# A change to a kernel

A Trainium2 kernel in raw Bass for eight cores. Each change is traced through the code before it is run; then its result is given, and at the end why.

## The inputs

From the reference program:

~~~python
kernel_name = 'mk_conv_preact_d2_conv_nchw256_r2_b7f186'
~~~

The reference program's inputs, by name, type and shape, before any split over the cores:

~~~text
x: float32 [16, 128, 56, 56]
L0_conv_ke_w: float32 [128, 16, 3, 3]
L0_conv_ke_g: float32 [128]
L0_conv_ke_b: float32 [128]
L0_conv_em1_w: float32 [64, 128, 1, 1]
L0_conv_em1_g: float32 [64]
L0_conv_em1_b: float32 [64]
L0_conv_em2_w: float32 [144, 32, 1, 1]
L0_conv_em2_bias: float32 [144]
L0_conv_gn_g: float32 [144]
L0_conv_gn_b: float32 [144]
L0_conv_c1_w: float32 [128, 64, 1, 1]
L0_conv_c1_g: float32 [128]
L0_conv_c1_b: float32 [128]
L0_conv_bn_g: float32 [128]
L0_conv_bn_b: float32 [128]
L0_conv_se1_w: float32 [64, 128, 1, 1]
L0_conv_se1_bias: float32 [64]
L0_conv_se_g: float32 [64]
L0_conv_se_b: float32 [64]
L0_conv_se2_w: float32 [256, 64, 1, 1]
L0_conv_se2_bias: float32 [256]
L1_conv_offset_w: float32 [18, 128, 3, 3]
L1_conv_offset_b: float32 [18]
L1_conv_deform_w: float32 [128, 128, 3, 3]
L1_conv_gn_gamma: float32 [128]
L1_conv_gn_beta: float32 [128]
~~~

## The kernel

This version passes the check below. Parts that the changes do not touch are left out, as marked.

~~~python
from contextlib import ExitStack
from itertools import groupby
import numpy as np
import concourse.bass as bass
from concourse import mybir
from concourse.alu_op_type import AluOpType as ALU
ACT = mybir.ActivationFunctionType
F32 = mybir.dt.float32
F32R = mybir.dt.float32r
BF16 = mybir.dt.bfloat16
I32 = mybir.dt.int32
C = 128
CORES = 8
IMAGES = 2
HW = 56
PIX = HW * HW
PADW = HW + 2
TAPS = 9
ROWS = 8
CHUNKS = HW // ROWS
CPX = ROWS * HW
EPS = 1e-5
BN_SCALE = float(np.float32(1.0) / np.sqrt(np.float32(1.0 + EPS)))
HID = 64
SP = 8
# ... lines 26 to 29 left out
TILES = (HW - WIN) // TSTEP + 1
EDGE = WIN - REACH - 1
SRC = WIN * WIN
START = [0] + [EDGE + TSTEP * i for i in range(TILES - 2)] + [HW - EDGE]
SIZE = [EDGE] + [TSTEP] * (TILES - 2) + [EDGE]
ORDER = list(range(TILES - 2)) + [TILES - 1, TILES - 2]
AXES = 2
OFFCH = AXES * TAPS
REP = 32
CROWS = 5
OFFK = 3 * REP + CROWS
OFF_ROUNDS = ((0, 1, 2, 3), (4, 5, 6))
QUARTER = 32
QUARTERS = C // QUARTER
COLS = 3
STAGED = COLS * QUARTER
# ... lines 46 to 49 left out
SLOW_SRC = SLOW_ROWS * HW
# ... lines 51 to 82 left out
        rows = range(START[ORDER[s]], START[ORDER[s]] + SIZE[ORDER[s]])
# ... lines 84 to 107 left out
def hats_at(g, t):
# ... lines 109 to 111 left out
    first = [q] if q % (TILES * TAPS) == 0 else []
    return first + ([q + 1] if (q + 1) % (TILES * TAPS) else [])
# ... lines 114 to 124 stand in the diff
    out = []
    if c < CHUNKS:
        out += [("ke", n, c, row) for row in range(COLS)] + [("k", n, c), ("c1", n, c), ("v", n, c)]
# ... lines 128 to 136 left out
def work_order():
    ke = lambda n, c: [("ke", n, c, row) for row in range(COLS)] + [("k", n, c)]
    c1 = lambda n, c: [("c1", n, c), ("v", n, c)]
    em1 = lambda n, c: [("em1", n, c), ("h", n, c)]
    em2 = lambda n, c: [("em2", n, c), ("w_stats", n, c)]
    tap = lambda n, c, *ps: [("tap", n, c, p) for p in ps]
    out = [("x_stats", 0), ("x_mean", 0), ("x_scale", 0), ("x_norm", 0), ("x_stats", 1), ("x_mean", 1), ("x_scale", 1),
           ("keep_clock", 10)]
    for c in range(CHUNKS + 2):
        turn = part_b_pieces(0, c)
        if c == 0:
            turn += [*em1(0, 0), ("keep_clock", 8)]
        elif c == 1:
# ... lines 150 to 158 stand in the diff
        rest += ke(1, s)[:1] if conv else []
        rest += [("w_stats", 1, s - 3)] if s >= 3 else []
        rest += ke(1, s)[1:2] if conv else []
# ... lines 162 to 169 left out
    for u in range(CHUNKS * TAPS):
# ... lines 171 to 174 left out
        while rest and spent * (CHUNKS - 1) * TAPS <= u * total:
            spent += cost.get(rest[0][0], 0)
# ... lines 177 to 187 stand in the diff
        early += [("y_relu", 1, c - 1)] if c else []
    steps = len(OFF_ROUNDS) * TAPS
    for u in range(steps):
# ... lines 191 to 200 stand in the diff
    def at(s, t, *stages):
        beside.setdefault((s, t), []).extend(stages)
# ... lines 203 to 244 left out
ORDER_OF_WORK = work_order()
ORDER_PLACE = {stage: i for i, stage in enumerate(ORDER_OF_WORK)}
SMALLS = ("x_mean", "w_mean", "rows", "hidden", "logits", "x1_mean", "d_mean", "far")
SMALL = {stage: i for i, stage in enumerate(stage for stage in ORDER_OF_WORK if stage[0] in SMALLS)}
ROOTS = ("x_scale", "w_scale", "x1_scale", "d_scale")
ROOT = {stage: i for i, stage in enumerate(stage for stage in ORDER_OF_WORK if stage[0] in ROOTS)}
def bank_uses():
    places, latest, taken, held = {}, {}, {}, set()
    beside_deform = [0]
    def take(use, *banks):
        before = []
        for b in banks:
            if latest.get(b) is not None and latest[b] not in before:
                before.append(latest[b])
            latest[b] = use
            taken[b] = len(places)
        places[use] = banks, before
# ... lines 262 to 264 left out
    def ring(use):
# ... lines 266 to 268 left out
        take(use, b)
        return b
# ... lines 271 to 277 stand in the diff
            take(("c1", *at), 2 if at[0] == 0 else 4)
        elif stage == "em1":
# ... lines 280 to 308 left out
BANKS = bank_uses()
class Steps:
    def __init__(self, sem, per):
        self.sem, self.per = sem, per
    def value(self, image, k):
        return image * self.per + k
def build(nc, dram):
    x_d, out_d = dram["x"], dram["out"]
    ctx = ExitStack()
    with ctx:
        def sb(name, shape, dt=F32, scope=ctx):
            return scope.enter_context(nc.sbuf_tensor(name, shape, dt))
        def sem(name, per=0):
            s = ctx.enter_context(nc.semaphore(name))
            return Steps(s, per)
        ident = sb("ident", [C, C])
        pair_avg = sb("pair_avg", [C, C])
        gsel = sb("gsel_sb", [C, C])
        ones = sb("ones_sb", [C, C])
# ... lines 328 to 334 left out
        inv_hi = sb("inv_hi", [C, TAPS, C], F32R)
        inv_lo = sb("inv_lo", [C, TAPS, C], F32R)
# ... lines 337 to 341 left out
        gn3 = sb("gn3", [C, 3, TAPS])
# ... lines 343 to 350 left out
        y_im = sb("y_im", [C, PIX])
# ... lines 352 to 357 left out
        st = sb("st", [C, CHUNKS, 6])
# ... lines 359 to 370 left out
        gw = sb("gw", [C, 3, TAPS])
        sums = sb("sums", [C, 2, IMAGES, CHUNKS])
        gap = sb("gap", [C, 4])
        att = sb("att", [C, 8])
# ... lines 375 to 385 left out
        S = sb("S", [C, s_edge + s_mid])
# ... lines 387 to 390 left out
        x_of = x_0, x_1
        xp_of = xp_0, xp
        vp_of = vp_0, vp
        h_of = h_0, h_im
        k_of = d_im, k_im
        y_of = xp_0[:].rearrange("p h w -> p (h w)")[:, 0:PIX], y_im
# ... lines 397 to 402 left out
        parts_of = (parts_view(d_im[:, 0:3 * CPX]), parts_view(y_im[:, PIX // 2:PIX // 2 + 3 * CPX]))
        rests_of = tuple(ap.rearrange("p (r q) -> p r q", r=rounds)
# ... lines 405 to 411 stand in the diff
        slow_g = S[0:SLOW_SRC, 0:SLOW_CHUNKS * C].rearrange("p (u c) -> p u c", c=C)
        slow_S = gT[0:SLOW_SRC].rearrange("p j c -> p (j c)")[:, 0:2 * CPX].rearrange("p (a q) -> p a q", a=2)
        pair = [ctx.enter_context(nc.psum_tensor(f"pair{i}", [C, 2, 512], F32)) for i in range(4)]
        bank = [pair[i // 2][:, i % 2, :] for i in range(8)]
        small = bank[7]
# ... lines 417 to 419 left out
        x_in = [[sem(f"x_in_{n}_{i}") for i in range(2)] for n in range(IMAGES)]
        coords_in = sem("coords_in")
        out_stored = sem("out_stored")
        pool_set = sem("pool_set")
        vecs_set = sem("vecs_set")
# ... lines 425 to 434 stand in the diff
        x_moments_ready = sem("x_moments_ready")
        x1_moments_ready = sem("x1_moments_ready")
# ... lines 437 to 452 left out
        h_read = sem("h_read", CHUNKS)
        h_ready = sem("h_ready", CHUNKS)
# ... lines 455 to 472 stand in the diff
        off_rest = sem("off_rest", rounds)
        off_mid = sem("off_mid", rounds)
        off_ready = sem("off_ready", rounds)
# ... lines 476 to 511 left out
            return im[:, t // 3 + c * ROWS:t // 3 + c * ROWS + ROWS, t % 3:t % 3 + HW]
        def chunk(im, c, n=C):
# ... lines 514 to 524 stand in the diff
            assert SIZE[b] == TSTEP or at == 0
            return S[0:SRC, at:at + TAPS * SIZE[b] * HW].rearrange("p (t r w) -> p t r w", t=TAPS, w=HW)
# ... lines 527 to 533 left out
        def part_of(i, p):
            rows = SIZE[band_of(i)]
# ... lines 536 to 551 left out
        def of(n, i):
            first = n % IMAGES * 4 + i
# ... lines 554 to 559 left out
        assert STAGED <= C and NORM_ROWS * NORM_PIECES == HW
        def slow_small(m):
# ... lines 562 to 574 stand in the diff
            def load_x(n):
                for i, (lo, hi) in enumerate(((0, HALF * CPX), (HALF * CPX, PIX))):
                    sp.dma_start(x_of[n][:, lo:hi], x_d[n][:, lo:hi]).then_inc(x_in[n][i].sem, 16)
# ... lines 578 to 633 left out
        def _(pool):
# ... lines 635 to 640 left out
            def root(n, i, kind):
                pool.wait_ge(gn_var.sem, i + 1)
                pool.tensor_tensor(rstd[:, of(n, kind)], var[:, of(n, kind)], half_neg[:], ALU.pow
                                   ).then_inc(gn_rstd.sem, 1)
# ... lines 645 to 658 stand in the diff
                if s == 0 and k == 0:
                    pool.wait_ge(xp1_ready.sem, xp1_ready.value(d + 1, 0))
# ... lines 661 to 664 left out
                for j in range(len(group(k))):
                    last = pool.tensor_copy(
                        win[:, w % 2, j * SRC:(j + 1) * SRC].rearrange("p (r w) -> p r w", w=WIN),
                        xp1_of[d][:, y:y + WIN, x + TSTEP * j:x + TSTEP * j + WIN])
                last.then_inc(win_copied.sem, 1)
            def clear_offsets(n):
# ... lines 671 to 691 stand in the diff
                    offsets_split(pool, pool, *at, parts_of[at[0]], rests_of[at[0]])
                elif stage_name == "r_clear":
# ... lines 694 to 718 left out
        def _(act):
            act.wait_ge(pool_set.sem, N_POOL)
            nc.scalar.activation(idle[:, 0:1], half_neg[:], ACT.Relu)
            def normalise_x(n):
                act.wait_ge(xp_scale.sem, n + 1)
                for rows in (slice(0, FIRST_ROWS[n]), slice(FIRST_ROWS[n], HW)):
                    nc.scalar.activation(inner(xp_of[n])[:, rows, :], rows3(x_of[n][:])[:, rows, :], ACT.Identity,
                                         scale=rstd[:, of(n, GN_X)], bias=shift[:, of(n, 0)]
# ... lines 727 to 732 stand in the diff
                                     ).then_inc(xp1_ready.sem, 1)
            def k_relu(n, c):
# ... lines 735 to 738 left out
                nc.scalar.activation(chunk(k_of[n], c), bank[BANKS["ke", n, c][0][0]][:, 0:CPX], ACT.Relu, scale=bns[:, 0:1],
                                     bias=vec("ke_b"), accum_out=sums[:, 0, n, c:c + 1]).then_inc(k_ready.sem, 1)
            def v_scale(n, c):
# ... lines 742 to 747 stand in the diff
                z = bank[BANKS["em1", n, c][0][0]][:, 0:CPX]
                nc.scalar.activation(chunk(h_of[n], c), z, ACT.Relu, scale=bns[:, 2:3], bias=vec("em1_b"))
                if u >= 2:
                    act.wait_ge(h_ready.sem, u - 1)
# ... lines 752 to 760 stand in the diff
                nc.scalar.activation(chunk(y_of[n], i), chunk(y_of[n], i), ACT.Copy, scale=att[:, 0:1]).then_inc(y_scaled.sem, 1)
            def offsets_first(n, i, place, parts):
                rows = len(OFF_ROUNDS[i]) * REP
# ... lines 764 to 769 stand in the diff
                n = SIZE[b] * SIZE[j]
                act.wait_ge(slot_mm.sem, SLOT["sample", i, k] + 1)
                src = bank[BANKS["sample", i, k][0][0]][:, 0:nt * n].rearrange("p (t q) -> p t q", t=nt)
                at = SIZE[b] * START[j]
                nc.scalar.activation(samples_of(i)[:, t0:t0 + nt, at:at + n], src, ACT.Copy,
                                     scale=1.0 if i < ACT_CUTS else -1.0).then_inc(slot_read.sem, 1)
            def read_conv(i, p):
                b = band_of(i)
                _, n, rows = part_of(i, p)
                got = bank[BANKS["conv", i, p][0][0]][:, 0:n]
                to = rows3(d_of[i // TILES])[:, START[b]:START[b] + rows, :]
# ... lines 781 to 814 left out
            def exponentials(n):
                act.wait_ge(logit_ready.sem, n + 1)
                nc.scalar.activation(att[:, 4:6], att[:, 2:4], ACT.Exp).then_inc(exp_ready.sem, 1)
# ... lines 818 to 821 left out
            for stage_name, *at in ORDER_OF_WORK:
# ... lines 823 to 825 left out
                    k_relu(*at)
                elif stage_name == "v":
# ... lines 828 to 837 stand in the diff
                    normalise_x1(at[0], x_of[at[0]], xp1_of[at[0]])
                elif stage_name == "off_split":
# ... lines 840 to 874 left out
        def _(dve):
# ... lines 876 to 885 left out
            def chain(steps, image, first=0):
                count = [first]
                def link(ins):
                    count[0] += 1
                    ins.then_inc(steps.sem, 1)
                    dve.wait_ge(steps.sem, steps.value(image, count[0]))
                return link
# ... lines 893 to 921 left out
            def h_low(n, c):
                u = n * CHUNKS + c
                dve.wait_ge(h_read.sem, u + 1)
                rest = chunk(h_of[n], c)[HID:C]
                nc.vector.tensor_tensor(rest, h_full[:, u % 2, :], rest, ALU.subtract).then_inc(h_ready.sem, 1)
            def w_stats(n, c):
# ... lines 928 to 930 left out
                nc.vector.bn_stats(st2[:, c, :], bank[second][last_tap, 0:CPX]).then_inc(em2_read.sem, 1)
            def w_moments(n):
# ... lines 933 to 940 left out
                nc.vector.tensor_tensor(mvw2[:, 2:3], mvw2[:, 0:1], mvw2[:, 0:1], ALU.mult).then_inc(w_moments_ready.sem, 1)
            def w_var(n):
                group_var(chain(w_chain, n, 2), n, SMALL["w_mean", n], ROOT["w_scale", n], GN_W)
            def w_scale(n):
                link = chain(w_chain, n, 4)
                j = ROOT["w_scale", n]
                gs, _ = norm_small(j)
                dve.wait_ge(gn_rstd.sem, j + 1)
# ... lines 949 to 973 stand in the diff
                    dve.wait_ge(v_ready.sem, v_ready.value(n, CHUNKS))
# ... lines 975 to 997 stand in the diff
                nc.vector.tensor_reduce(gap[:, 0:1], sums[:, 0, n, :], AX, ALU.add)
                link(nc.vector.tensor_reduce(gap[:, 1:2], sums[:, 1, n, :], AX, ALU.add))
                nc.vector.tensor_scalar(gap[:, 2:3], gap[:, 0:1], gap[:, 1:2], 1.0 / PIX, ALU.add, ALU.mult
                                        ).then_inc(gap_ready.sem, 1)
            def attention_hidden(n):
                i = SMALL["hidden", n]
                dve.wait_ge(small_mm.sem, i + 1)
                nc.vector.tensor_scalar(se_t[:, 0:1], small[0:HID, 0:1], vec("se1_bias", HID), bns[0:HID, 4:5],
                                        ALU.add, ALU.mult).then_inc(small_read.sem, 1)
                dve.wait_ge(small_read.sem, i + 1)
                nc.vector.tensor_scalar(se_t[:, 1:2], se_t[:, 0:1], vec("se_b", HID), 0.0, ALU.add, ALU.max
                                        ).then_inc(t_ready.sem, 1)
            def attention_logits(n):
# ... lines 1011 to 1014 left out
                nc.vector.tensor_tensor(att[:, 0:2], small[:, 0:2], vecs[:, b0:b0 + 2], ALU.add).then_inc(small_read.sem, 1)
                dve.wait_ge(small_read.sem, i + 1)
# ... lines 1017 to 1019 left out
            def attention_weights(n):
                link = chain(att_chain, n, 2)
# ... lines 1022 to 1024 left out
                link(nc.vector.tensor_scalar(att[:, 0:2], att[:, 4:6], att[:, 7:8], None, ALU.mult))
            def x1_sum(n, i):
# ... lines 1027 to 1041 stand in the diff
                gs, _ = norm_small(j)
                group_var(chain(x1_chain, n, 2), n, i, j, GN_X1)
                dve.wait_ge(gn_rstd.sem, j + 1)
                nc.vector.tensor_scalar(shift[:, of(n, 1)], gs[:, 0:1], rstd[:, of(n, GN_X1)], -1.0, ALU.mult, ALU.mult
# ... lines 1046 to 1051 stand in the diff
            def offsets_rest(n, i, place, parts, rests):
                rows = len(OFF_ROUNDS[i]) * REP
                dve.wait_ge(off_hi.sem, off_hi.value(n, i + 1))
                nc.vector.scalar_tensor_tensor(rests[0:rows, i, :], place[0:rows, 0:CPX], vec("offset_b", rows), parts[0:rows, 0, i, :],
                                               ALU.add, ALU.subtract).then_inc(off_rest.sem, 1)
            def offsets_reach(n, i, parts):
                rows = len(OFF_ROUNDS[i]) * REP
# ... lines 1059 to 1061 left out
            def far_most():
# ... lines 1063 to 1067 left out
            def far_flag():
                i = SMALL["far",]
                dve.wait_ge(small_mm.sem, i + 1)
                nc.vector.tensor_copy(flag_f[:], small[0:1, 0:1]).then_inc(small_read.sem, 1)
# ... lines 1072 to 1116 left out
            def d_norm(n, i, j):
                link = chain(d_chain, n, 1)
# ... lines 1119 to 1123 left out
                nc.vector.tensor_tensor(shift[:, of(n, 3)], vec("gn_beta"), tmp, ALU.subtract).then_inc(d_scale.sem, 1)
            def final_sum(n, i):
# ... lines 1126 to 1140 stand in the diff
                    normalise_x1(at[0], x_of[at[0]], xp1_of[at[0]])
                elif stage_name == "x1_scale":
                    x1_scale(*at, SMALL["x1_mean", at[0]], ROOT[here])
# ... lines 1144 to 1150 stand in the diff
                    d_norm(*at, SMALL["d_mean", at[0]], ROOT[here])
                elif stage_name == "finish" and at[0] == IMAGES - 1:
                    final_sum(*at)
            dve.wait_ge(flag_set.sem, 1)
            with dve.If(dve.value_load(flag_i[0:1, 0:1], min_val=0, max_val=C) > 0):
                for m in range(IMAGES):
# ... lines 1157 to 1169 left out
                    for c in range(CHUNKS):
# ... lines 1171 to 1184 left out
                        nc.vector.bn_stats(std[:, c, :], bank[5][:, 0:CPX]).then_inc(slow_stats.sem, 1)
# ... lines 1186 to 1189 left out
        def _(pe):
            mm = nc.tensor.matmul
            def bank_free(*use):
                for kind, *at in BANKS[use][1]:
                    if kind in SMALLS:
                        pe.wait_ge(small_read.sem, SMALL[(kind, *at)] + 1)
                    elif kind == "ke":
                        pe.wait_ge(k_ready.sem, k_ready.value(at[0], at[1] + 1))
                    elif kind == "c1":
                        pe.wait_ge(v_ready.sem, v_ready.value(at[0], at[1] + 1))
                    elif kind == "em1":
                        pe.wait_ge(h_read.sem, h_read.value(at[0], at[1] + 1))
                    elif kind == "em2":
# ... lines 1203 to 1208 stand in the diff
                        pe.wait_ge(p_ready.sem, at[0] + 1)
                    elif kind == "sources":
                        pe.wait_ge(win_read.sem, at[0] + 1)
                    else:
                        pe.wait_ge(slot_read.sem, SLOT[(kind, *at)] + 1)
            def keep_clock(times):
                for _ in range(times):
                    mm(bank[0][:, 0:C], pair_avg[:], pair_avg[:], start=True, stop=True)
            def group_mean(kind, ready, image):
                pe.wait_ge(ready.sem, image + 1)
                mm(small[:, 0:3], pair_avg[:], mv[:, kind, :], start=True, stop=True).then_inc(small_mm.sem, 1)
            def kernel_mean(n):
                pe.wait_ge(w_moments_ready.sem, n + 1)
                mm(small[:, 0:3], gsel[:], mvw[:], start=True, stop=False)
# ... lines 1223 to 1229 stand in the diff
                    bank_free("ke", n, c)
                g = next(i for i, cs in enumerate(KE_GROUPS[n]) if c in cs)
# ... lines 1232 to 1234 left out
                place = bank[BANKS["ke", n, c][0][0]]
                for i in range(QUARTERS):
                    seen = stage[KE_BUFFER[n][g]][:, i, :].rearrange("p (h w) -> p h w", w=PADW)[:, top:top + ROWS, 0:HW]
                    last = mm(place[i * QUARTER:(i + 1) * QUARTER, 0:CPX], ke_w[:, i, row, :], seen,
                              start=row == 0, stop=row == COLS - 1)
                if row == COLS - 1:
                    last.then_inc(ke_mm.sem, 1)
            def c1(n, c):
                bank_free("c1", n, c)
                pe.wait_ge(xp_ready.sem, xp_ready.value(n + 1, 0))
                mm(bank[BANKS["c1", n, c][0][0]][:, 0:CPX], c1_w[:], shifted(xp_of[n], 4, c), start=True, stop=True
                   ).then_inc(c1_mm.sem, 1)
            def em1(n, c):
                bank_free("em1", n, c)
                pe.wait_ge(k_ready.sem, k_ready.value(n, c + 1))
                o = bank[BANKS["em1", n, c][0][0]][:, 0:CPX]
                mm(o, em1_w[:, 0, :], shifted(xp_of[n], 4, c), start=True, stop=False)
                mm(o, em1_w[:, 1, :], chunk(k_of[n], c), start=False, stop=True).then_inc(em1_mm.sem, 1)
            def em2(n, c):
                bank_free("em2", n, c)
                pe.wait_ge(h_ready.sem, h_ready.value(n, c + 1))
                first, second = BANKS["em2", n, c][0]
                for o, cols in ((bank[first][:, 0:CPX], slice(0, C)), (bank[second][last_tap, 0:CPX], slice(C, None))):
                    mm(o, em2_hi[:, cols], chunk(h_of[n], c), start=True, stop=False)
                    last = mm(o, em2_lo[:, cols], chunk(h_of[n], c), start=False, stop=True)
                last.then_inc(em2_mm.sem, 1)
# ... lines 1261 to 1268 stand in the diff
                mm(place, inv_lo[:, TAP_ORDER[p], :], chunk(h_of[n], c), start=False, stop=True).then_inc(we_mm.sem, 1)
            def attention_hidden(n):
                pe.wait_ge(gap_ready.sem, n + 1)
                mm(small[0:HID, 0:1], se1_w[:], gap[:, 2:3], start=True, stop=True).then_inc(small_mm.sem, 1)
            def attention_logits(n):
# ... lines 1274 to 1279 stand in the diff
                for j, c in enumerate(OFF_ROUNDS[i]):
                    last = mm(place[j * REP:(j + 1) * REP, 0:CPX], off_w[:, t, :], shifted(x, t, c),
                              start=t == 0, stop=t == TAPS - 1)
                if t == TAPS - 1:
                    last.then_inc(off_mm.sem, 1)
# ... lines 1285 to 1315 left out
            def step(g, t):
# ... lines 1317 to 1336 left out
                    convolution(*share)
                if g < BANDS and t in WIN_AT:
# ... lines 1339 to 1345 stand in the diff
            for stage_name, *at in ORDER_OF_WORK:
                if (stage_name, *at) == ("off", 0, 0, 0):
# ... lines 1348 to 1414 left out
        first = g * per % QUARTER
# ... lines 1416 to 1418 left out
    em1 = np.zeros((C, 2, HID), f)
# ... lines 1420 to 1496 left out
~~~

## The check

Each version is built for the chip and then run in the instruction-level simulator with its race detector on. The run must end, and the outputs must be finite and agree with the reference within bounds. A version can fail by a data race, a semaphore race, a deadlock, NaN or inf, wrong values, a read of memory that it has not written, or a refusal by the build. The simulator fills memory that was never written with NaN and refuses most reads of bytes that still belong to an earlier tile. The race detector takes semaphore waits and drains, with what follows from them, as order. Queue order serves between TensorE's matmuls and transposes, except in the row-tile case below; on another engine it does not order a compute instruction's write after an earlier compute instruction's read, whatever the distance. It also counts as data races, when nothing orders them, two engines on one PSUM bank and 32-partition quadrant, reads included; two matmuls from different row tiles of one tiling mode into one bank and quadrant; and two Pool instructions in which different Q7 cores both read or both write the same 16 partitions, the cores being counted from each operand's start partition. A wait on an engine's compute instruction covers its earlier compute instructions. Most reads of SBUF or PSUM bytes last written under another tensor's name are refused, padding included.

## Change 1, to the kernel above

~~~diff
--- before.py
+++ after.py
@@ -114,11 +114,23 @@
 RING, CONV_WORK = ring_uses()
 SLOT = {use: i for i, use in enumerate(use for step in RING for at in step for use in at)}
 TAP_ORDER = (0, 5, 6, 7, 8, 1, 2, 3, 4)
-PAIR_FIRST, PAIR_SECOND = (1, 3), (2, 4)
-PAIR_ADDED = (3, 5)
-ADDS = TAPS - 1 - len(PAIR_FIRST)
-EARLY = 3
+PAIRS, LAST_PAIRS = ((1, 2, 3), (3, 4, 5)), ((1, 2, 3), (3, 4, 5), (5, 6, 7), (7, 8, 8))
+ADDS = TAPS - 1 - len(PAIRS)
+IMAGE_ADDS = (CHUNKS - 1) * ADDS + TAPS - 1 - len(LAST_PAIRS)
+IMAGE_PAIRS = (CHUNKS - 1) * len(PAIRS) + len(LAST_PAIRS)
+def pairs_of(c):
+    return LAST_PAIRS if c == CHUNKS - 1 else PAIRS
+def second_of(c, p):
+    return next((j for j, pair in enumerate(pairs_of(c)) if pair[1] == p), None)
+def added_at(c):
+    pairs = {first: at for first, _, at in pairs_of(c)}
+    return [(p, pairs.get(p, p)) for p in range(1, TAPS) if second_of(c, p) is None]
+def sums_to(c):
+    return min((c + 1) * ADDS, IMAGE_ADDS)
+EARLY = 4
 BESIDE_OFF = 3
+ROW_BANKS = ((7, 3, 6), (7, 6, 7))
+BY_PE = (1, 3, 5)
 FINISH = CHUNKS
 ACT_CUTS = CHUNKS - EARLY
 def part_b_pieces(n, c):
@@ -150,9 +162,9 @@
             turn = [stage for stage in turn if stage[0] not in ("em1", "h")] + [("x_norm", 1)]
         out += turn
     k = ke(1, 0) + ke(1, 1)
-    out += [("w_moments", 0), *k[0:4], ("w_mean", 0), ("w_var", 0), ("w_scale", 0), ("diag", 0, 0), *c1(1, 0), *k[4:6]]
-    out += [("rows", 0, 0), ("diag", 0, 1), ("weights", 0, 0), *k[6:8], ("rows", 0, 1), ("diag", 0, 2), ("weights", 0, 1)]
-    out += [*c1(1, 1), ("rows", 0, 2), ("weights", 0, 2), *em1(1, 0), ("h_low", 1, 0)]
+    out += [("w_moments", 0), *k[0:4], ("w_mean", 0), ("w_var", 0), ("w_scale", 0), *[("diag", 0, p) for p in range(3)]]
+    out += [*c1(1, 0), *k[4:6], *[("rows", 0, p) for p in range(3)], ("weights", 0, 0), ("weights", 0, 1), ("w_low", 0, 0)]
+    out += [("weights", 0, 2), ("w_low", 0, 1), ("w_low", 0, 2), *k[6:8], *c1(1, 1), *em1(1, 0), ("h_low", 1, 0)]
     rest = []
     for s in range(2, CHUNKS + 2):
         conv, mixed = s < CHUNKS, s <= CHUNKS
@@ -177,11 +189,14 @@
             out += [rest.pop(0)]
     out += [*rest, ("w_stats", 1, CHUNKS - 1)]
     out += [("w_moments", 1), ("w_mean", 1), ("y_relu", 0, CHUNKS - 1), ("gap", 0), ("w_var", 1), ("hidden", 0), ("w_scale", 1)]
-    out += [("logits", 0), ("exp", 0), ("att", 0), ("keep_clock", 30)]
-    out += [("x1_sum", 0, i) for i in range(CHUNKS + 2)]
-    out += [("x1_moments", 0), ("x1_mean", 0), ("keep_clock", 18), ("x1_scale", 0)]
+    out += [("logits", 0), ("exp", 0), ("att", 0), ("keep_clock", 8), ("x1_diag", 0)]
+    out += [("x1_mm", 0, c) for c in BY_PE]
+    for c in range(0, CHUNKS, 2):
+        out += [("x1_dve", 0, c)]
+        out += [("x1_dve", 0, c - 1)] if c else []
+    out += [("x1_moments", 0), ("x1_mean", 0), ("keep_clock", 14), ("x1_scale", 0)]
     out += [("x1_norm", 0, i) for i in range(NORM_PIECES)]
-    out += [("r_clear", 0), ("diag", 1, 0), ("diag", 1, 1), ("diag", 1, 2)]
+    out += [("r_clear", 0), *[("diag", 1, p) for p in range(3)]]
     early = []
     for c in range(EARLY):
         early += tap(1, c, *range(TAPS))
@@ -191,10 +206,11 @@
         i, t = divmod(u, TAPS)
         out += [("off", 0, i, t)]
         if u < BESIDE_OFF:
-            out += [("rows", 1, u), ("weights", 1, u)]
-        else:
-            beside_off = steps - BESIDE_OFF
-            out += early[(u - BESIDE_OFF) * len(early) // beside_off:(u + 1 - BESIDE_OFF) * len(early) // beside_off]
+            out += [("rows", 1, u), ("weights", 1, u), ("w_low", 1, u)]
+        elif u % 2:
+            beside_off = (steps - BESIDE_OFF + 1) // 2
+            v = (u - BESIDE_OFF) // 2
+            out += early[v * len(early) // beside_off:(v + 1) * len(early) // beside_off]
         if t == TAPS - 1:
             out += [("off_split", 0, i)]
     beside = {}
@@ -271,7 +287,9 @@
     step = None
     for stage, *at in ORDER_OF_WORK:
         if stage in SMALLS:
-            take((stage, *at), 7)
+            take((stage, *at), ROW_BANKS[at[0]][at[1]] if stage == "rows" else 7)
+        elif stage == "x1_mm":
+            take((stage, *at), BY_PE.index(at[1]))
         elif stage == "ke" and at[2] == 0:
             take(("ke", *at[:2]), at[1] % 2 if at[0] == 0 else 0)
         elif stage == "c1":
@@ -405,7 +423,7 @@
                          for ap in (d_im[:, 3 * CPX:(3 + rounds) * CPX], k_im[:, 0:rounds * CPX]))
         h_full = y_im[HID:C, 0:2 * CPX].rearrange("p (t q) -> p t q", t=2)
         diag = y_im[:, 2 * CPX:2 * CPX + TAPS * C].rearrange("p (t c) -> p t c", t=TAPS)
-        w_full = y_im[:, 2 * CPX + TAPS * C:2 * CPX + (TAPS + 3) * C].rearrange("p (t c) -> p t c", t=3)
+        w_full = y_im[:, 2 * CPX + TAPS * C:2 * CPX + (TAPS + 6) * C].rearrange("p (b t c) -> p b t c", b=2, t=3)
         slow_x = sampled[:, s_edge:s_edge + CPX]
         slow_y = sampled[:, s_edge + CPX:s_edge + 3 * CPX].rearrange("p (a q) -> p a q", a=2)
         slow_samp = sampled[:, 0:s_edge].rearrange("p (t q) -> p t q", t=TAPS)
@@ -425,10 +443,10 @@
         small_mm = sem("small_mm")
         small_read = sem("small_read")
         x_chain = sem("x_chain", 4)
-        w_chain = sem("w_chain", 7)
+        w_chain = sem("w_chain", 6)
         x1_chain = sem("x1_chain", 4)
-        y_scaled = sem("y_scaled", CHUNKS)
-        x1_part = sem("x1_part", CHUNKS)
+        y_scaled = sem("y_scaled")
+        x1_part = sem("x1_part")
         d_chain = sem("d_chain", 5)
         att_chain = sem("att_chain", 5)
         far_chain = sem("far_chain")
@@ -455,18 +473,23 @@
         em2_mm = sem("em2_mm", CHUNKS)
         em2_read = sem("em2_read", CHUNKS)
         diag_ready = sem("diag_ready", 3)
+        gw_ready = sem("gw_ready")
         w_first = sem("w_first", 3)
         w_ready = sem("w_ready", 3)
         we_mm = sem("we_mm", CHUNKS * TAPS)
         prod_ready = sem("prod_ready", CHUNKS * TAPS)
-        pair_ready = sem("pair_ready", CHUNKS * len(PAIR_ADDED))
-        added = sem("added", CHUNKS * ADDS)
+        pair_ready = sem("pair_ready", IMAGE_PAIRS)
+        added = sem("added", IMAGE_ADDS)
         y_ready = sem("y_ready", CHUNKS)
         gap_ready = sem("gap_ready", 1)
         t_ready = sem("t_ready", 1)
         logit_ready = sem("logit_ready", 1)
         exp_ready = sem("exp_ready", 1)
-        x1_ready = sem("x1_ready", CHUNKS)
+        x1_ready = sem("x1_ready")
+        x1_half = sem("x1_half")
+        x1_mm = sem("x1_mm")
+        x1_kept = sem("x1_kept")
+        att_diag = sem("att_diag")
         r_cleared = sem("r_cleared", 1)
         off_mm = sem("off_mm", rounds)
         off_hi = sem("off_hi", rounds)
@@ -514,11 +537,11 @@
             return im[0:n, c * CPX:(c + 1) * CPX]
         def rows3(ap):
             return ap.rearrange("p (r w) -> p r w", w=HW)
-        PROD_SLOTS = CHUNKS - len(PAIR_ADDED)
+        PROD_SLOTS = CHUNKS - len(PAIRS)
         def prod(n, i):
             return shifted(prod_of[n], 4, i)
-        def add_of(p):
-            return PAIR_FIRST.index(p) if p in PAIR_FIRST else p - 3
+        def add_of(c, p):
+            return [product for product, _ in added_at(c)].index(p)
         def s_of(g):
             b = band_of(g)
             at = 0 if g % 2 == 0 else s_edge
@@ -562,13 +585,16 @@
             return len(SMALL) + 2 * m
         def slow_root(m):
             return len(ROOT) + 2 * m
+        def offsets_third(engine, ops, n, i, parts, rests):
+            rows = len(OFF_ROUNDS[i]) * REP
+            second, third, rest = parts[0:rows, 1, i, :], parts[0:rows, 2, i, :], rests[0:rows, i, :]
+            engine.wait_ge(off_mid.sem, off_mid.value(n, i + 1))
+            ops.tensor_tensor(third, rest, second, ALU.subtract).then_inc(off_ready.sem, 1)
         def offsets_split(engine, ops, n, i, parts, rests):
             rows = len(OFF_ROUNDS[i]) * REP
-            second, third, rest = parts[0:rows, 1, i, :], parts[0:rows, 2, i, :], rests[0:rows, i, :]
             engine.wait_ge(off_rest.sem, off_rest.value(n, i + 1))
-            ops.tensor_copy(second, rest).then_inc(off_mid.sem, 1)
-            engine.wait_ge(off_mid.sem, off_mid.value(n, i + 1))
-            ops.tensor_tensor(third, rest, second, ALU.subtract).then_inc(off_ready.sem, 1)
+            ops.tensor_copy(parts[0:rows, 1, i, :], rests[0:rows, i, :]).then_inc(off_mid.sem, 1)
+            offsets_third(engine, ops, n, i, parts, rests)
         block = ctx.enter_context(nc.Block())
         @block.sync
         def _(sp):
@@ -645,14 +671,22 @@
             def take_wait(i):
                 pool.tensor_tensor(idle[:, i % 4:i % 4 + 1], half_neg[:], half_neg[:], ALU.mult)
             def add(n, c, j):
-                if j < len(PAIR_ADDED):
-                    pool.wait_ge(pair_ready.sem, pair_ready.value(n, c * len(PAIR_ADDED) + j + 1))
+                if j < len(pairs_of(c)):
+                    pool.wait_ge(pair_ready.sem, pair_ready.value(n, c * len(PAIRS) + j + 1))
                 else:
-                    pool.wait_ge(prod_ready.sem, prod_ready.value(n, c * TAPS + j + 4))
+                    pool.wait_ge(prod_ready.sem, prod_ready.value(n, c * TAPS + added_at(c)[j][0] + 1))
                 if j:
                     pool.wait_ge(added.sem, added.value(n, c * ADDS + j))
                 y = rows3(chunk(y_of[n], c))
                 pool.tensor_tensor(y, y, prod(n, (c * ADDS + j) % PROD_SLOTS), ALU.add).then_inc(added.sem, 1)
+            def h_low(n, c, sums):
+                u = n * CHUNKS + c
+                pool.wait_ge(h_read.sem, u + 1)
+                if sums:
+                    pool.wait_ge(added.sem, sums)
+                rest = chunk(h_of[n], c)[HID:C]
+                pool.tensor_tensor(rest, h_full[:, u % 2, :], rest, ALU.subtract).then_inc(h_ready.sem, 1)
+                pool.wait_ge(h_ready.sem, u + 1)
             def windows(g, k):
                 w = WIN_GROUPS * g + k
                 d, s = divmod(g, TILES)
@@ -671,21 +705,24 @@
                 pool.wait_ge(xp1_ready.sem, xp1_ready.value(n + 1, 0))
                 pool.memset(R_of[n][0:3 * REP, :], 0.0).then_inc(r_cleared.sem, 1)
             def x1_first(n, i):
-                pool.wait_ge(y_scaled.sem, y_scaled.value(n, i + 1))
+                pool.wait_ge(y_scaled.sem, i + 1)
                 pool.tensor_tensor(chunk(x_of[n], i), chunk(x_of[n], i), chunk(y_of[n], i), ALU.add).then_inc(x1_part.sem, 1)
             def final_sum(n, i, d, x):
                 pool.wait_ge(d_ready.sem, d_ready.value(n, i + 1))
                 pool.tensor_tensor(chunk(d, i), chunk(d, i), chunk(x, i), ALU.add).then_inc(y2_ready.sem, 1)
+            sums = 0
             kinds = {"x_scale": GN_X, "w_scale": GN_W, "x1_scale": GN_X1, "d_scale": GN_D}
             for stage_name, *at in ORDER_OF_WORK:
                 if stage_name in kinds:
                     root(at[0], ROOT[(stage_name, *at)], kinds[stage_name])
                 elif stage_name == "tap":
                     n, c, p = at
-                    if p in PAIR_ADDED:
-                        add(n, c, PAIR_ADDED.index(p))
-                    if p >= PAIR_ADDED[-1]:
-                        add(n, c, add_of(p))
+                    for j, (_, turn) in enumerate(added_at(c)):
+                        if turn == p:
+                            add(n, c, j)
+                            sums += 1
+                elif stage_name == "h_low" and at[0]:
+                    h_low(*at, sums)
                 elif stage_name == "x1_sum" and at[1] < CHUNKS:
                     x1_first(*at)
                 elif stage_name == "off_split" and at[0]:
@@ -727,6 +764,8 @@
                                          ).then_inc(xp_ready.sem, 1)
             def normalise_x1(n, x, to):
                 act.wait_ge(xp1_scale.sem, n + 1)
+                if n == 0:
+                    act.wait_ge(x1_kept.sem, len(BY_PE))
                 r = slice(0, NORM_ROWS)
                 nc.scalar.activation(inner(to)[:, r, :], rows3(x[:])[:, r, :], ACT.Identity,
                                      scale=rstd[:, of(n, GN_X1)], bias=shift[:, of(n, 1)]
@@ -742,6 +781,15 @@
                 act.wait_ge(c1_mm.sem, c1_mm.value(n, c + 1))
                 nc.scalar.activation(shifted(vp_of[n], 4, c), rows3(bank[BANKS["c1", n, c][0][0]][:, 0:CPX]), ACT.Identity,
                                      scale=bns[:, 1:2], bias=vec("c1_b")).then_inc(v_ready.sem, 1)
+            def w_diag(n, part):
+                if part == 0:
+                    act.wait_ge(gw_ready.sem, n + 1)
+                for t in range(3 * part, 3 * part + 3):
+                    last = nc.scalar.activation(diag[:, t, :], ident[:], ACT.Copy, scale=gw[:, 0, t:t + 1])
+                last.then_inc(diag_ready.sem, 1)
+            def weights_high(n, part):
+                act.wait_ge(small_read.sem, SMALL["rows", n, part] + 1)
+                nc.scalar.activation(inv_hi[:, 3 * part:3 * part + 3, :], w_full[:, part % 2], ACT.Copy).then_inc(w_first.sem, 1)
             def h_relu(n, c):
                 u = n * CHUNKS + c
                 act.wait_ge(em1_mm.sem, u + 1)
@@ -752,9 +800,17 @@
                 nc.scalar.activation(h_full[:, u % 2, :], z[HID:C], ACT.Relu, scale=bns[HID:C, 2:3],
                                      bias=vec("em1_b")[HID:C]).then_inc(h_read.sem, 1)
             def y_relu(n, c):
-                act.wait_ge(added.sem, added.value(n, (c + 1) * ADDS))
+                act.wait_ge(added.sem, added.value(n, sums_to(c)))
                 nc.scalar.activation(chunk(y_of[n], c), chunk(y_of[n], c), ACT.Relu, scale=bns[:, 3:4],
                                      bias=vec("bn_b"), accum_out=sums[:, 1, n, c:c + 1]).then_inc(y_ready.sem, 1)
+            def x1_diag(n):
+                act.wait_ge(att_chain.sem, att_chain.value(n + 1, 0))
+                for j in range(2):
+                    nc.scalar.activation(diag[:, j, :], ident[:], ACT.Copy, scale=att[:, j:j + 1]).then_inc(att_diag.sem, 1)
+            def x1_keep(n, c):
+                i = BY_PE.index(c)
+                act.wait_ge(x1_mm.sem, i + 1)
+                nc.scalar.activation(chunk(x_of[n], c), bank[BANKS["x1_mm", n, c][0][0]][:, 0:CPX], ACT.Copy).then_inc(x1_kept.sem, 1)
             def y_scale(n, i):
                 if i == 0:
                     act.wait_ge(att_chain.sem, att_chain.value(n + 1, 0))
@@ -764,6 +820,9 @@
                 act.wait_ge(off_mm.sem, off_mm.value(n, i + 1))
                 nc.scalar.activation(parts[0:rows, 0, i, :], place[0:rows, 0:CPX], ACT.Identity,
                                      bias=vec("offset_b", rows)).then_inc(off_hi.sem, 1)
+                if n == 0:
+                    act.wait_ge(off_rest.sem, off_rest.value(n, i + 1))
+                    nc.scalar.activation(parts[0:rows, 1, i, :], rests_of[0][0:rows, i, :], ACT.Copy).then_inc(off_mid.sem, 1)
             def read_sample(i, k):
                 b = band_of(i)
                 j, t0, nt = pieces(SIZE[b])[k]
@@ -828,10 +887,18 @@
                     v_scale(*at)
                 elif stage_name == "h":
                     h_relu(*at)
+                elif stage_name == "diag":
+                    w_diag(*at)
+                elif stage_name == "weights":
+                    weights_high(*at)
                 elif stage_name == "y_relu":
                     y_relu(*at)
                 elif stage_name == "exp":
                     exponentials(*at)
+                elif stage_name == "x1_diag":
+                    x1_diag(*at)
+                elif stage_name == "x1_mm":
+                    x1_keep(*at)
                 elif stage_name == "x1_sum" and at[1] < CHUNKS:
                     y_scale(*at)
                 elif stage_name == "x1_norm" and at[1] == 0:
@@ -949,25 +1016,24 @@
                 nc.vector.tensor_scalar(gw[:, 0, :], gn3[:, 0, :], rstd[:, of(n, GN_W)], None, ALU.mult)
                 link(nc.vector.tensor_scalar(gw[:, 2, :], gn3[:, 2, :], gs[:, 0:1], None, ALU.subtract))
                 link(nc.vector.tensor_tensor(gw[:, 2, :], gw[:, 2, :], gw[:, 0, :], ALU.mult))
-                link(nc.vector.tensor_tensor(gw[:, 1, :], gw[:, 2, :], gn3[:, 1, :], ALU.add))
-            def w_diag(n, part):
-                for t in range(3 * part, 3 * part + 3):
-                    last = nc.vector.tensor_scalar(diag[:, t, :], ident[:], gw[:, 0, t:t + 1], None, ALU.mult)
-                last.then_inc(diag_ready.sem, 1)
+                nc.vector.tensor_tensor(gw[:, 1, :], gw[:, 2, :], gn3[:, 1, :], ALU.add).then_inc(gw_ready.sem, 1)
             def weights(n, part):
+                i = SMALL["rows", n, part]
                 taps = slice(3 * part, 3 * part + 3)
-                i = SMALL["rows", n, part]
+                rows = bank[BANKS["rows", n, part][0][0]]
                 dve.wait_ge(small_mm.sem, i + 1)
-                if n or part:
-                    dve.wait_ge(w_ready.sem, w_ready.value(n, part))
+                if n or part >= 2:
+                    dve.wait_ge(w_ready.sem, w_ready.value(n, part - 1))
                 nc.vector.tensor_tensor(
-                    w_full.rearrange("p t (g s) -> p t g s", s=SP), small[:, 0:3 * C].rearrange("p (t g s) -> p t g s", t=3, s=SP),
+                    w_full[:, part % 2].rearrange("p t (g s) -> p t g s", s=SP),
+                    rows[:, 0:3 * C].rearrange("p (t g s) -> p t g s", t=3, s=SP),
                     em2_w[:].rearrange("p (t g) -> p t g", t=TAPS)[:, taps, :].unsqueeze(3).broadcast_to([C, 3, KGROUPS, SP]),
                     ALU.mult).then_inc(small_read.sem, 1)
-                dve.wait_ge(small_read.sem, i + 1)
-                nc.vector.tensor_copy(inv_hi[:, taps, :], w_full).then_inc(w_first.sem, 1)
+            def weights_low(n, part):
+                taps = slice(3 * part, 3 * part + 3)
                 dve.wait_ge(w_first.sem, w_first.value(n, part + 1))
-                nc.vector.tensor_tensor(inv_lo[:, taps, :], w_full, inv_hi[:, taps, :], ALU.subtract).then_inc(w_ready.sem, 1)
+                nc.vector.tensor_tensor(inv_lo[:, taps, :], w_full[:, part % 2], inv_hi[:, taps, :], ALU.subtract
+                                        ).then_inc(w_ready.sem, 1)
             def tap(n, c, p):
                 t, u = TAP_ORDER[p], c * TAPS + p
                 if u == 0:
@@ -975,23 +1041,25 @@
                 dve.wait_ge(we_mm.sem, we_mm.value(n, u + 1))
                 if p == 0:
                     to = rows3(chunk(y_of[n], c))
-                elif p in PAIR_SECOND:
-                    if c:
-                        dve.wait_ge(pair_ready.sem, pair_ready.value(n, (c - 1) * len(PAIR_ADDED) + PAIR_SECOND.index(p) + 1))
-                    to = prod(n, PROD_SLOTS + PAIR_SECOND.index(p))
+                elif second_of(c, p) is not None:
+                    pairs_before = c * len(PAIRS) + second_of(c, p)
+                    if pairs_before >= len(PAIRS):
+                        dve.wait_ge(pair_ready.sem, pair_ready.value(n, pairs_before - len(PAIRS) + 1))
+                    to = prod(n, PROD_SLOTS + pairs_before % len(PAIRS))
                 else:
-                    i = c * ADDS + add_of(p)
+                    i = c * ADDS + add_of(c, p)
                     if i >= PROD_SLOTS:
                         dve.wait_ge(added.sem, added.value(n, i - PROD_SLOTS + 1))
                     to = prod(n, i % PROD_SLOTS)
                 place = bank[BANKS["tap", n, u][0][0]]
                 nc.vector.scalar_tensor_tensor(to, rows3(place[:, 0:CPX]), gw[:, 1, t:t + 1],
                                                shifted(vp_of[n], t, c), ALU.add, ALU.mult).then_inc(prod_ready.sem, 1)
-                if p in PAIR_ADDED:
-                    j = PAIR_ADDED.index(p)
-                    dve.wait_ge(prod_ready.sem, prod_ready.value(n, c * TAPS + PAIR_SECOND[j] + 1))
-                    first = prod(n, (c * ADDS + j) % PROD_SLOTS)
-                    nc.vector.tensor_tensor(first, first, prod(n, PROD_SLOTS + j), ALU.add).then_inc(pair_ready.sem, 1)
+                for j, (first, second, turn) in enumerate(pairs_of(c)):
+                    if turn == p:
+                        dve.wait_ge(prod_ready.sem, prod_ready.value(n, c * TAPS + second + 1))
+                        sum_to = prod(n, (c * ADDS + add_of(c, first)) % PROD_SLOTS)
+                        nc.vector.tensor_tensor(sum_to, sum_to, prod(n, PROD_SLOTS + j % len(PAIRS)), ALU.add
+                                                ).then_inc(pair_ready.sem, 1)
             def attention_gap(n):
                 link = chain(att_chain, n)
                 dve.wait_ge(y_ready.sem, y_ready.value(n, CHUNKS))
@@ -1027,15 +1095,31 @@
                 x = x_of[n]
                 if 1 <= i <= CHUNKS:
                     c = i - 1
-                    dve.wait_ge(x1_part.sem, x1_part.value(n, c + 1))
+                    dve.wait_ge(x1_part.sem, c + 1)
                     nc.vector.scalar_tensor_tensor(chunk(x, c), chunk(k_of[n], c), att[:, 1:2], chunk(x, c), ALU.mult, ALU.add
                                                    ).then_inc(x1_ready.sem, 1)
                 if i >= 2:
                     c = i - 2
-                    dve.wait_ge(x1_ready.sem, x1_ready.value(n, c + 1))
+                    dve.wait_ge(x1_ready.sem, CHUNKS - len(BY_PE) + c + 1)
                     last = nc.vector.bn_stats(st[:, c, :], chunk(x, c))
                     if c == CHUNKS - 1:
                         chain(x1_chain, n)(last)
+            def x1_dve(c):
+                x = x_of[0]
+                if c in BY_PE:
+                    dve.wait_ge(x1_mm.sem, BY_PE.index(c) + 1)
+                    last = nc.vector.bn_stats(st[:, c, :], bank[BANKS["x1_mm", 0, c][0][0]][:, 0:CPX])
+                else:
+                    i = c // 2
+                    nc.vector.scalar_tensor_tensor(chunk(x, c), chunk(y_of[0], c), att[:, 0:1], chunk(x, c), ALU.mult, ALU.add
+                                                   ).then_inc(x1_half.sem, 1)
+                    dve.wait_ge(x1_half.sem, i + 1)
+                    nc.vector.scalar_tensor_tensor(chunk(x, c), chunk(k_of[0], c), att[:, 1:2], chunk(x, c), ALU.mult, ALU.add
+                                                   ).then_inc(x1_ready.sem, 1)
+                    dve.wait_ge(x1_ready.sem, i + 1)
+                    last = nc.vector.bn_stats(st[:, c, :], chunk(x, c))
+                if c == BY_PE[-1]:
+                    chain(x1_chain, 0)(last)
             def x1_moments(n):
                 moments(chain(x1_chain, n, 1), st[:], MV_X1, x1_moments_ready)
             def x1_scale(n, i, j):
@@ -1046,6 +1130,8 @@
                                         ).then_inc(xp1_scale.sem, 1)
             def normalise_x1(n, x, to):
                 dve.wait_ge(xp1_scale.sem, n + 1)
+                if n == 0:
+                    dve.wait_ge(x1_kept.sem, len(BY_PE))
                 r = slice(NORM_ROWS, HW)
                 nc.vector.tensor_scalar(inner(to)[:, r, :], rows3(x[:])[:, r, :], rstd[:, of(n, GN_X1)], shift[:, of(n, 1)],
                                         ALU.mult, ALU.add).then_inc(xp1_ready.sem, 1)
@@ -1126,15 +1212,17 @@
                 d = d_of[n]
                 dve.wait_ge(d_ready.sem, d_ready.value(n, i + 1))
                 nc.vector.tensor_tensor(chunk(d, i), chunk(d, i), chunk(x_of[n], i), ALU.add).then_inc(y2_ready.sem, 1)
-            stages = {"x_stats": x_stats, "x_scale": x_scale, "h_low": h_low, "w_stats": w_stats,
-                      "w_moments": w_moments, "w_var": w_var, "w_scale": w_scale, "diag": w_diag, "weights": weights, "tap": tap,
+            stages = {"x_stats": x_stats, "x_scale": x_scale, "w_stats": w_stats,
+                      "w_moments": w_moments, "w_var": w_var, "w_scale": w_scale, "weights": weights, "w_low": weights_low, "tap": tap,
                       "gap": attention_gap, "hidden": attention_hidden, "logits": attention_logits,
-                      "att": attention_weights, "x1_sum": x1_sum, "x1_moments": x1_moments, "far_most": far_most, "far_flag": far_flag,
+                      "att": attention_weights, "x1_sum": x1_sum, "x1_dve": lambda n, c: x1_dve(c), "x1_moments": x1_moments, "far_most": far_most, "far_flag": far_flag,
                       "step": step, "d_moments": d_moments}
             for stage_name, *at in ORDER_OF_WORK:
                 here = (stage_name, *at)
                 if stage_name in stages:
                     stages[stage_name](*at)
+                elif stage_name == "h_low" and at[0] == 0:
+                    h_low(*at)
                 elif here == ("x_norm", 0):
                     prepare()
                 elif stage_name == "x1_norm" and at[1]:
@@ -1144,7 +1232,7 @@
                 elif stage_name == "off_split":
                     offsets_rest(*at, bank[BANKS[("off", *at)][0][0]], parts_of[at[0]], rests_of[at[0]])
                     if at[0] == 0:
-                        offsets_split(dve, nc.vector, *at, parts_of[0], rests_of[0])
+                        offsets_third(dve, nc.vector, *at, parts_of[0], rests_of[0])
                 elif stage_name == "off_reach":
                     offsets_reach(*at, parts_of[at[0]])
                 elif stage_name == "d_scale":
@@ -1203,6 +1291,9 @@
                         pe.wait_ge(em2_read.sem, em2_read.value(at[0], at[1] + 1))
                     elif kind == "tap":
                         pe.wait_ge(prod_ready.sem, prod_ready.value(at[0], at[1] + 1))
+                    elif kind == "x1_mm":
+                        pe.wait_ge(x1_kept.sem, BY_PE.index(at[1]) + 1)
+                        pe.wait_ge(x1_moments_ready.sem, 1)
                     elif kind == "off":
                         pe.wait_ge(off_rest.sem, off_rest.value(at[0], at[1] + 1))
                     elif kind == "hats":
@@ -1223,7 +1314,8 @@
                 mm(small[:, 0:3], gsel[last_tap], mvw2, start=False, stop=True).then_inc(small_mm.sem, 1)
             def kernel_rows(n, part):
                 pe.wait_ge(diag_ready.sem, diag_ready.value(n, part + 1))
-                mm(small[:, 0:3 * C], ones[:], diag[:, 3 * part:3 * part + 3, :].rearrange("p t c -> p (t c)"), start=True, stop=True
+                place = bank[BANKS["rows", n, part][0][0]]
+                mm(place[:, 0:3 * C], ones[:], diag[:, 3 * part:3 * part + 3, :].rearrange("p t c -> p (t c)"), start=True, stop=True
                    ).then_inc(small_mm.sem, 1)
             def ke(n, c, row):
                 if row == 0:
@@ -1261,8 +1353,9 @@
             def tap(n, c, p):
                 u = c * TAPS + p
                 bank_free("tap", n, u)
+                if u < TAPS:
+                    pe.wait_ge(w_ready.sem, w_ready.value(n, TAP_ORDER[p] // 3 + 1))
                 if u == 0:
-                    pe.wait_ge(w_ready.sem, w_ready.value(n, 3))
                     pe.wait_ge(h_ready.sem, h_ready.value(n, CHUNKS))
                 place = bank[BANKS["tap", n, u][0][0]][:, 0:CPX]
                 mm(place, inv_hi[:, TAP_ORDER[p], :], chunk(h_of[n], c), start=True, stop=False)
@@ -1274,6 +1367,14 @@
                 pe.wait_ge(t_ready.sem, n + 1)
                 mm(small[:, 0:1], se2_w[:, 0, :], se_t[:, 1:2], start=True, stop=True)
                 mm(small[:, 1:2], se2_w[:, 1, :], se_t[:, 1:2], start=True, stop=True).then_inc(small_mm.sem, 1)
+            def x1_sums(n, c):
+                bank_free("x1_mm", n, c)
+                place = bank[BANKS["x1_mm", n, c][0][0]][:, 0:CPX]
+                mm(place, ident[:], chunk(x_of[n], c), start=True, stop=False)
+                pe.wait_ge(att_diag.sem, 1)
+                mm(place, diag[:, 0, :], chunk(y_of[n], c), start=False, stop=False)
+                pe.wait_ge(att_diag.sem, 2)
+                mm(place, diag[:, 1, :], chunk(k_of[n], c), start=False, stop=True).then_inc(x1_mm.sem, 1)
             def offsets(n, i, t, x, place):
                 if i == 0 and t == 0:
                     pe.wait_ge(xp1_ready.sem, xp1_ready.value(n + 1, 0))
@@ -1339,7 +1440,7 @@
                     transposes(g, WIN_AT.index(t))
             stages = {"ke": ke, "c1": c1, "em1": em1, "em2": em2, "rows": kernel_rows, "w_mean": kernel_mean, "tap": tap,
                       "hidden": attention_hidden, "logits": attention_logits, "far": far_count, "step": step,
-                      "keep_clock": keep_clock}
+                      "x1_mm": x1_sums, "keep_clock": keep_clock}
             means = {"x_mean": (MV_X, x_moments_ready), "x1_mean": (MV_X1, x1_moments_ready),
                      "d_mean": (MV_D, d_moments_ready)}
             pe.wait_ge(pair_in.sem, 16)
~~~

### Trace

1. The hunks in the diff's order.
- Pair tables: `PAIRS`/`LAST_PAIRS`, `ADDS` = 8-2 = 6, `IMAGE_ADDS` = 6*6+8-4 = 40, `IMAGE_PAIRS` = 6*2+4 = 16, `EARLY` 4, `ROW_BANKS`, `BY_PE`.
- Work order: diag, rows, weights and w_low regrouped; image 0's x1 sum becomes `x1_diag`, `x1_mm` and `x1_dve`, with `keep_clock` 8 and 14.
- Early taps go on odd off steps.
- Bank uses: rows in banks 7/3/6 and 7/6/7; `x1_mm` in banks 0, 1, 2.
- `w_full` gets two buffers in `y_im`.
- Semaphores: `w_chain` 6; `gw_ready`, `x1_half`, `x1_mm`, `x1_kept`, `att_diag` new.
- Offsets: image 0's second part moves to ACT.
- Pool: pair adds, `h_low` for image 1.
- ACT: `w_diag`, `weights_high`, `x1_diag`, `x1_keep`, waits in `normalise_x1`.
- DVE: `weights`, `weights_low`, `tap`, `x1_dve`.
- PE: `bank_free` for `x1_mm`, rows placement, tap waits, `x1_sums`.

2. Do the pair tables agree in their counts? For c < 6, `pairs_of` has seconds 2 and 4, so `added_at` gives (1,3), (3,5), (5,5), (6,6), (7,7), (8,8): six, equal to `ADDS`. For c = 6 the seconds are 2, 4, 6, 8 and the list is (1,3), (3,5), (5,7), (7,8): four. 6*6+4 = 40 matches `IMAGE_ADDS`, and `sums_to(6)` = min(42, 40) = 40. Pairs: 6*2+4 = 16. In `add`, `j < len(pairs_of(c))` holds for entries whose first product opens a pair, so each waits on the right `pair_ready` value. The counts close.

3. Do product slots collide? `PROD_SLOTS` = 5, and slots 5 and 6 hold the seconds. In the last chunk, second 6 has `pairs_before` = 12+2 = 14 and waits for `pair_ready` 13, the pair that last read slot 5. At c = 0 the values 0 and 1 do not wait. For add i = 5, the wait is `added` 1, whose Pool instruction read slot 0. This closes.

4. Is `w_full` safe with two buffers? Its end is 896 + 15*128 = 2816 elements, below 3136. The DVE order is weights 0, weights 1, w_low 0, weights 2, and part 2 waits for `w_ready` 1, after w_low 0, which itself waited for ACT's `w_first` 1. For image 1 part 0, `w_ready.value(1, -1)` = 2 covers image 0's part 1, while buffer 0 was last read by part 2. That third count has been waited for by PE in tap of image 0 (`w_ready.value(n, TAP_ORDER[p] // 3 + 1)` reaches 3), and DVE waits for a later PE instruction through `small_mm`. Covered by that chain.

5. Is `diag` overwritten too early by ACT? `x1_diag` follows `att_chain`, which lies after image 0's rows were read. `w_diag(1, 0)` waits only for `gw_ready` 2, already met, but ACT has by then waited for `x1_mm` 3 in `x1_keep`, so PE's reads of `diag[:, 0:2]` are finished. This closes.

6. Rows in banks 7, 3 and 6: `kernel_rows` waits only for `diag_ready`; whether the PE loop calls `bank_free` for small stages is in left-out lines, so nothing is concluded from it. `weights` reads the bank by DVE alone, and ACT reads `w_full` in SBUF, which is legal.

7. Offsets on ACT for image 0: `off_rest` comes from DVE after `off_hi`, then ACT writes part 1 and raises `off_mid`, and `offsets_third` on DVE waits for that. DVE issues `offsets_rest` before the third, so no cycle. ACT and DVE do not read the PSUM place together, because DVE waits for `off_hi`.

8. The `x1_mm` bank readers. PE ends each sum with `.then_inc(x1_mm.sem, 1)`. ACT in `x1_keep` does `act.wait_ge(x1_mm.sem, i + 1)` and reads `bank[BANKS["x1_mm", n, c][0][0]][:, 0:CPX]`. DVE in `x1_dve` does `dve.wait_ge(x1_mm.sem, BY_PE.index(c) + 1)` and runs `bn_stats` on the same bank. Does anything order the two reads? Trip c = 1, bank 0: both need `x1_mm` >= 1. DVE before it ran chunks 0 and 2, which wait only for `x1_half` and `x1_ready`, both raised by DVE. ACT before it ran `x1_diag`, waiting for `att_chain`. Neither waits for the other. Trip c = 3, bank 1, value 2, and c = 5, bank 2, value 3: the same. `x1_kept` is awaited only in `normalise_x1` and in `bank_free`, both later than the `bn_stats`. The other direction is empty too: ACT's `x1_keep` waits for nothing that DVE raises after `att`.

9. What does that mean on the chip? All 128 partitions of one bank are read by ScalarE and VectorE without order. The Trainium skill's PSUM page says that any two of the three engines on one bank and quadrant collide, reads against reads included. The race detector counts the same pair as a data race. DVE's bn_stats probably begins later, since its two earlier chunks take time, but time is not an order for a detector that takes waits and drains.

10. A second place on bank 0: after `x1_mean` comes `("keep_clock", 14)`, which runs `mm(bank[0][:, 0:C], ...)` with no wait of its own. PE has waited for `x1_moments_ready`, a DVE event that follows the `bn_stats` of chunk 1, but DVE had not waited for `x1_kept`. So ACT's read of bank 0 in `x1_keep(0, 1)` is not ordered before PE's write. The `bank_free` entry for `x1_mm` waits for both events, but `keep_clock` does not call it. This is a second unordered pair, a write against a read.

11. Other x1 accesses: PE reads odd chunks of x and ACT overwrites them after `x1_mm`; DVE writes only even chunks 0, 2, 4, 6. `normalise_x1` on both engines waits for `x1_kept` 3. `x1_dve` order is 0, 2, 1, 4, 3, 6, 5, so `BY_PE[-1]` = 5 is the last and raises `x1_chain`. For image 1, `x1_ready` starts at CHUNKS - 3 = 4, matching the four even chunks. No deadlock shows: PE needs `att_diag` from ACT, which needs only `att_chain`.

12. Pool `h_low` for image 1 waits for `h_read` and the adds already issued, then for its own `h_ready`; ACT's wait at u >= 2 is for `h_ready` u-1. This closes on the printed lines.

13. Weighing: the values look right and no cycle shows. The ACT and DVE reads of banks 0, 1 and 2 are unordered on every schedule and are met first; the `keep_clock` write on bank 0 follows as a second instance. The forecast is a data race, a PSUM bank conflict.

Verdict before the run: it fails with a data race (chance of passing: 7 in 100).

### Result

The version failed with a data race.

~~~text
PsumBankConflict: PSUM bank conflict (core 0): Activation READ(pair0) and the earlier DVE READ(pair0) both use PSUM bank 0, partitions 0-31, and nothing orders them: the earlier instruction is DVE instruction #206 and engine Activation is only synchronized with DVE instructions through #199.
Prior Instruction I-10674 : DVE BNStats wait:S[x1_mm]>=1 out=[dt.float32@st_set+6:[[42, 128], [1, 6]]] in=[dt.float32@pair0_set:[[1024, 128], [1, 448]]] 
Current Instruction I-1246 : ACT Activation wait:S[x1_mm]>=1 out=[dt.float32@x_0_set+448:[[3136, 128], [1, 448]]] in=[dt.float32@pair0_set:[[1024, 128], [1, 448]], 0, 1, 0] func=ActivationFunctionType.Copy  update:S[x1_kept]++1
~~~

## Trying a fix

Step 8 found it: with `x1_mm` >= 1 met, DVE BNStats I-10674 and ACT I-1246 both read `pair0` bank 0. ACT is synchronized with DVE only through #199, short of #206. Step 10's `keep_clock` write is the companion slip. One DVE wait on `x1_kept` orders both.

~~~diff
--- before.py
+++ after.py
@@ -1108,5 +1108,5 @@
                 x = x_of[0]
                 if c in BY_PE:
-                    dve.wait_ge(x1_mm.sem, BY_PE.index(c) + 1)
+                    dve.wait_ge(x1_kept.sem, BY_PE.index(c) + 1)
                     last = nc.vector.bn_stats(st[:, c, :], bank[BANKS["x1_mm", 0, c][0][0]][:, 0:CPX])
                 else:
~~~

Each `bn_stats` now follows ACT's copy, and through ACT's wait also the matmuls. `x1_moments_ready` then carries ACT's read of bank 0 to PE before `keep_clock`. ACT's copies need nothing that DVE raises after `att`, so no cycle appears, and no count changes. The main risk is a later fault that this early stop hid, in the image 1 rows, the Pool adds or left-out lines; the printed chains there close. Chance of passing: 79 in 100.

The patched version passed the check.

The run confirms that waiting for `x1_kept` removes the conflict and that no later fault was hidden behind it; the patched version was not run on a chip. The patch cures the fault. It gives up the possible overlap of ACT's copy with DVE's `bn_stats` of the same chunk, and keeps the rest of the change. `bn_stats` still reads PSUM, so the `x1_moments_ready` wait in `bank_free` keeps its purpose. The printed lines show no other place to mend.

## Why change 1 failed

The rule, in the message and the Trainium skill's PSUM page: two engines may not use one PSUM bank and quadrant unordered, two reads included. Before the change there was neither `x1_dve` nor `x1_keep`; `x1_sum` read its chunks in SBUF.

A chip can be harmed: the skill page gives `PSUM_COLLISION` and wrong read data when such reads overlap. Whether these two overlap there is not run.

The trace in hindsight. The forecast was right, by the real cause. Step 8 decided it.

One guess is at odds with the result. Step 9 says "DVE's bn_stats probably begins later", but the message calls the DVE read the earlier instruction; the finding did not rest on it.

Step 10's second fault, `keep_clock` writing bank 0 against ACT's read, follows from the printed lines, but no run reported it. The patched version does not have it: `x1_kept` precedes the `bn_stats`, and PE waits for `x1_moments_ready` after that.

Step 6 left open whether small stages call `bank_free`; those lines are not printed. The patched version passed, but that does not show what those lines say.

To carry over. When a change gives a matmul's PSUM result two readers on ScalarE and VectorE, check that one is ordered after the other, directly or through other waits. A shared wait on the matmul does not order the two readers, and unordered accesses by two engines to one bank and quadrant conflict, even when both are reads.
